# A change to a kernel

A Trainium2 kernel in raw Bass. Each change is traced through the code before it is run; then its result is given, and at the end why.

## The inputs

From the reference program:

~~~python
kernel_name = 'mk_sandwich_d1_jaxref_r8_2bfc5d'
~~~

The reference program's inputs, by name, type and shape:

~~~text
L0_attn_x: float32 [8, 512, 128]
L0_attn_wq: float32 [1, 128, 128]
L0_attn_wk: float32 [1, 128, 128]
L0_attn_wv: float32 [1, 128, 128]
L0_attn_wo: float32 [1, 128, 128]
L0_ffn_g1: float32 [128]
L0_ffn_g2: float32 [128]
L0_ffn_w_down: float32 [128, 64]
L0_ffn_wq: float32 [64, 64]
L0_ffn_wk: float32 [64, 64]
L0_ffn_wv: float32 [64, 64]
L0_ffn_w_up: float32 [64, 128]
L0_ffn_router_w: float32 [128, 8]
L0_ffn_w1: float32 [8, 128, 256]
L0_ffn_w2: float32 [8, 256, 128]
L0_ffn_w3: float32 [8, 128, 256]
~~~

## The kernel

This version passes the check below. Parts that the changes do not touch are left out, as marked.

~~~python
from contextlib import ExitStack
import concourse.bass as bass
from concourse import mybir
F32 = mybir.dt.float32
U32 = mybir.dt.uint32
BF16 = mybir.dt.bfloat16
ACT = mybir.ActivationFunctionType
ALU = mybir.AluOpType
AX = mybir.AxisListType.X
P = 128
NB = 8
T = 512
NT = T // P
D = 128
L = 64
H = 16
HD = L // H
R = 4
G = H // R
SLOTS = 8
NE = 8
F = 256
FH = F // P
EPS = 1e-5
SCALE_A = 1.0 / D
SCALE_B = HD ** -0.5
A_BLOCKS = (((0, 0), (1, 0), (2, 0), (3, 0)), ((1, 1), (2, 1), (3, 1), (3, 3)), ((2, 2), (3, 2)))
PV_STEPS = ("m_pv0", "m_pv1", "f_pv2", "f_pv3")
O_STEPS = ("m_o0", "f_o1", "f_o2", "f_o3")
MAX_JOBS = [(3, r, 1) for r in range(R)] + [(2, r, 1) for r in range(R)] + [(1, 0, 2), (1, 2, 2), (0, 0, R)]
PT_AT = {0: 0, 1: 512, 3: 896}
EXPS = R + 1
ORDER = {
# ... lines 34 to 59 left out
FILL_ORDER = {
# ... lines 61 to 72 left out
SECOND_ORDER = {
# ... lines 74 to 88 left out
LEAD_ORDER = {
# ... lines 90 to 111 left out
TRAIL_ORDER = {
    "PE": """
        m_x1_0 f_pv2 m_shift0 m_x1_1 m_x1_2 m_e00 m_e01 f_o1 m_x1_3 m_e02 m_x1_4 m_e03 m_x1_5 f_pv3 m_x1_6
        m_e04 m_x1_7 m_x1_8 m_x1_9 m_x1_10 m_x2_0 p_hT m_x2_1 m_shift1 m_x2_2 p_cT f_o2 m_e10 m_x2_3 p_qkv0
        f_o3 m_e11 m_x2_4 p_qkv1 m_e12 m_x2_5 f_oT m_x2_6 m_e13 m_x2_7 m_x2_8 f_up m_pv0 m_x2_9 m_x2_10
        m_x3_0 m_e14 m_shift2 m_x3_1 m_e20 m_x3_2 m_e21 m_x3_3 m_e22 m_x3_4 m_x3_5 f_tT m_e23 m_x3_6 p_k0
        m_x3_7 p_k1 f_logits m_e24 m_x3_8 m_pv1 m_o0 m_x3_9 p_q0 m_x3_10 p_q1 m_shift3 f_rank m_e30 p_x0
        p_x1 p_x2 p_x3 m_e31 p_x4 p_x5 p_x6 m_e32 p_x7 m_e33 p_x8 p_x9 m_e34 p_x10""",
    "ACT": """
        f_pv2 m_e00 m_e01 m_e02 m_e03 f_pv3 p_keep p_hT m_e04 p_cT m_e10 p_qkv0 m_e11 p_qkv1 f_oT f_sq m_e12
        m_pv0 m_e13 m_e14 m_e20 m_e21 p_slot0 f_tT p_slot1 m_e22 m_e23 p_slot2 m_pv1 p_q0 f_exp p_q1 m_e24
        m_e30 m_e31 m_e32 m_e33 m_e34""",
    "DVE": """
        m_cut0 m_x1_0 p_rnorm m_shift0 m_x1_1 m_x1_2 m_x1_3 m_x1_4 p_stats m_x1_5 f_o1 p_norm m_x1_6 m_x1_7
        p_ms m_x1_8 m_x1_9 m_x1_10 m_cut1 m_x2_0 m_shift1 m_x2_1 f_o2 m_x2_2 f_o3 m_x2_3 m_x2_4 m_x2_5
        m_x2_6 m_x2_7 f_up m_x2_8 m_x2_9 m_x2_10 m_cut2 m_x3_0 f_ms m_shift2 m_x3_1 p_rope p_cut m_x3_2
        m_x3_3 m_x3_4 m_x3_5 p_k0 p_k1 m_x3_6 f_logits m_x3_7 f_route0 f_route1 m_x3_8 f_route2 f_route3
        m_o0 m_x3_9 m_x3_10 m_cut3 m_shift3 f_at f_rank p_x0 p_x1 p_x2 p_x3 p_x4 f_count p_x5 p_x6 p_x7 p_x8
        p_x9 p_x10""",
    "POOL": """
        p_x1 p_rstd p_rs p_rope p_cut f_rs f_t0 p_slots f_t1 f_send0 f_send1 f_send2 f_send3 f_send4 f_send5
        f_send6 f_send7""",
    "SP": """
        p_rows""",
}
DRAIN_ORDER = {
    "PE": """
        m_x1_0 f_pv2 m_shift0 m_x1_1 m_x1_2 m_e00 m_e01 f_o1 m_x1_3 m_e02 m_x1_4 m_e03 m_x1_5 f_pv3 m_x1_6
        m_e04 m_x1_7 m_x1_8 m_x1_9 m_x1_10 m_x2_0 m_x2_1 m_shift1 m_x2_2 f_o2 m_e10 m_x2_3 f_o3 m_e11 m_x2_4
        m_e12 m_x2_5 f_oT m_x2_6 m_e13 m_x2_7 m_x2_8 f_up m_pv0 m_x2_9 m_x2_10 m_x3_0 m_e14 m_shift2 m_x3_1
        m_e20 m_x3_2 m_e21 m_x3_3 m_e22 m_x3_4 m_x3_5 f_tT m_e23 m_x3_6 m_x3_7 f_logits m_e24 m_x3_8 m_pv1
        m_o0 m_x3_9 m_x3_10 m_shift3 f_rank m_e30 m_e31 m_e32 m_e33 m_e34""",
    "ACT": """
        f_pv2 m_e00 m_e01 m_e02 m_e03 f_pv3 m_e04 m_e10 m_e11 f_oT f_sq m_e12 m_pv0 m_e13 m_e14 m_e20 m_e21
        f_tT m_e22 m_e23 m_pv1 f_exp m_e24 m_e30 m_e31 m_e32 m_e33 m_e34""",
    "DVE": """
        m_cut0 m_x1_0 m_shift0 m_x1_1 m_x1_2 plan0 m_x1_3 m_x1_4 m_x1_5 f_o1 m_x1_6 m_x1_7 m_x1_8 m_x1_9 m_x1_10
        m_cut1 m_x2_0 m_shift1 m_x2_1 f_o2 m_x2_2 f_o3 m_x2_3 m_x2_4 plan1 plan2 m_x2_5 m_x2_6 m_x2_7 f_up m_x2_8 m_x2_9
        m_x2_10 m_cut2 m_x3_0 f_ms m_shift2 m_x3_1 m_x3_2 m_x3_3 m_x3_4 m_x3_5 m_x3_6 f_logits m_x3_7
        f_route0 f_route1 m_x3_8 f_route2 f_route3 m_o0 m_x3_9 m_x3_10 m_cut3 m_shift3 f_at f_rank f_count""",
    "POOL": """
        f_rs f_t0 f_t1 f_send0 f_send1 f_send2 f_send3 f_send4 f_send5 f_send6 f_send7""",
    "SP": """
        """,
}
LAST_ORDER = {
    "PE": """
        tile f_pv2 tile f_o1 f_pv3 tile f_o2 f_o3 tile f_oT tile f_up tile tile tile f_tT tile f_logits
        tile tile f_rank tile tile tile tile plan tile tile tile tile tile tile tile tile tile""",
    "ACT": """
        tile f_pv2 tile f_pv3 tile tile f_oT tile tile f_sq tile tile f_tT tile tile tile f_exp
        tile tile tile tile tile tile tile tile tile tile tile tile tile""",
    "DVE": """
        tile plan3 tile f_o1 tile f_o2 f_o3 tile tile f_up tile f_ms tile tile tile f_logits f_route0 tile
        f_route1 f_route2 f_route3 f_at f_rank plan4 tile plan5 tile tile tile plan6 tile tile tile tile
        tile tile tile tile tile tile""",
    "POOL": """
        tile tile tile tile tile tile f_rs f_t0 f_t1 tile tile tile tile f_send0 f_send1 f_send2 tile f_send3 f_send4
        tile f_send5 f_send6 tile f_send7 tile tile tile tile tile tile tile tile tile tile tile tile""",
    "SP": """
        """,
}
LISTS = {"a": FILL_ORDER, "ap": SECOND_ORDER, "apm": LEAD_ORDER, "pmf": TRAIL_ORDER, "mf": DRAIN_ORDER, "f": LAST_ORDER}
def steps(stages, engine):
    return [s for s in LISTS.get(stages, ORDER)[engine].split() if s[0] in stages or s[:4] in ("warm", "tile", "plan")]
def is_max(job):
    return job[1:3] == "_x"
def max_name(g, n):
    return f"m_x{g}_{n}" if g else f"p_x{n}"
def jobs(stages):
    return [s for s in steps(stages, "PE") if "_e" not in s and s[:4] not in ("warm", "tile", "plan")]
NTOK = NB * T
TOP = 2
ROW = D + 2
REGION = NTOK + P
TILES = (TOP * NTOK + NE * (P - 1)) // P
SPARE = TILES - TOP * NTOK // P
FULL = NTOK // P
BUFS = 8
E_CREDIT = BUFS
SOON = 4
EARLY = SOON * NE - (NE - 1)
LATE = TILES - EARLY
POWS = 5
PADS_AT = 21
GROUPS = {0: EARLY, EARLY: 24, EARLY + 24: LATE - 24}
EARLY_PAD, LATE_PAD = -(-EARLY // 4) * 4, -(-LATE // 4) * 4
DIFF_AT, SEL_AT, PLACE_AT, ROUTE_OPS = 12, 13, 21, 23
CREDIT = 1
N_FIRST, N_SECOND, N_CONSTS, N_WEIGHTS, N_FILLS = 4, 6, 13, 2 + NE, 6
ROUND = float(1 << 23)
FINAL_AT = [41 + 5 * b for b in range(NB - 1)]
LOAD_AT, SUM_AT, STATS_AT, MEAN_AT, POW_AT, CENTRE_AT, OUT_AT, STORE_AT = 3, 1, 2, 3, 3, 4, 9, 20
def tiles_before_end_of(b):
    return EARLY + NE if b < SOON - 1 else NE * (b + 1) + NE - 1
def due(n, lag):
    b = (n - lag - FINAL_AT[0]) // 5
    return b if 0 <= b < NB - 1 and FINAL_AT[b] + lag == n else None
def left(lag):
    return [b for b in range(NB) if b == NB - 1 or FINAL_AT[b] + lag > TILES]
KZ_WORDS = 2 * G * R * T // 2
KZ_FIRST = KZ_WORDS // 4
class Tile:
    def __init__(self, u, c):
        self.u, self.c, self.n = u, c, BUFS * u + c
        self.buf, self.half, self.turn = c % BUFS, c % 2, u + c // BUFS
    def __add__(self, d):
        return Tile(self.u, self.c + d)
    def exists(self):
        return not isinstance(self.n, int) or 0 <= self.n < TILES
def tile_step(k, body, begin=lambda first, count: None):
    if k in GROUPS:
        begin(k, GROUPS[k])
    body(Tile(0, k - 2))
class Batch:
    def __init__(self, n, parity):
        self.n, self.parity, self.now = n, parity, n + 1
class Rings:
    def __init__(self, full, free, order, before):
        self.full, self.free, self.before = full, free, before
        self.order = ([j for j in order if is_max(j)], [j for j in order if not is_max(j)])
    def index(self, job):
        ring = not is_max(job)
        return self.order[ring].index(job) + self.before[ring][1]
    def bank(self, job):
        return self.index(job) % 2 + (0 if is_max(job) else 2)
    def turns(self, job):
        return self.index(job) // 2
    def count(self, job):
        return self.turns_before(self.bank(job)) + self.turns(job) + 1
    def turns_before(self, bank):
        return self.before[bank // 2][0]
def wait(eng, sem, value):
    if not (isinstance(value, int) and value <= 0):
        eng.wait_ge(sem, value)
def program(nc, x, wq_a, wk_a, wv_a, wo_a, g1, g2, w_down, wq_b, wk_b, wv_b, w_up, router_w,
            w1, w2, w3, cos_a, sin_a, cos_b, sin_b, ident_f, future, future_t, first_slot, region_at,
            full_tiles, tile_numbers, up_to, result_at, before, padding, out):
    with ExitStack() as ctx:
        def sb(name, shape, dt=F32):
            return ctx.enter_context(nc.sbuf_tensor(name, shape, dt))
        def ps(name, shape, dt=F32):
            return ctx.enter_context(nc.psum_tensor(name, shape, dt))
        def sem(name):
            return ctx.enter_context(nc.semaphore(name))
        wqkv_a = sb("wqkv_a_sb", [P, 3 * D])
        wo_sb = sb("wo_sb", [P, D])
        wdown_sb = sb("wdown_sb", [P, L])
        wqkv_b = sb("wqkv_b_sb", [L, 3 * L])
        wup_sb = sb("wup_sb", [L, D])
        router_sb = sb("router_sb", [P, NE])
        g1_sb = sb("g1_sb", [P, 1])
        g2_sb = sb("g2_sb", [P, 1])
        cos_a_sb = sb("cos_a_sb", [P, NT, D])
        sin_a_sb = sb("sin_a_sb", [P, NT, D])
        cos_b_sb = sb("cos_b_sb", [P, 2, NT, L])
        sin_b_sb = sb("sin_b_sb", [P, 2, NT, L])
        idf = sb("idf", [P, P])
        idb = sb("idb", [P, P], BF16)
        future_sb = sb("future_sb", [P, R, P], BF16)
# ... lines 272 to 281 left out
        a_qkv = sb("a_qkv_sb", [P, NT, 3 * D])
        a_work = sb("a_work", [P, 2, NT * 2 * D])
        a_m1, a_m2 = (a_work[:, n, :].rearrange("p (t a d) -> p t a d", t=NT, a=2) for n in range(2))
        a_qT = sb("a_qT_sb", [P, T])
        a_kT = sb("a_kT_sb", [P, T])
# ... lines 287 to 290 left out
        a_ri = sb("a_ri", [P, NT])
        a_pT = a_work[:, :, :].rearrange("p n w -> p (n w)")[:, 0:3 * T].rearrange("p (n w) -> p n w", n=3)
        p_st = sb("p_st", [P, NT, 6])
        p_mv = sb("p_mv", [P, NT, 2])
        p_ve = sb("p_ve", [P, NT])
        p_rstd = sb("p_rstd", [P, NT])
        p_m1 = sb("p_m1", [P, NT])
        p_m2 = sb("p_m2", [P, NT])
        p_ms = sb("p_ms", [P, NT])
        p_rs = sb("p_rs", [P, NT])
        p_hT = sb("p_hT_sb", [P, T])
        p_cT = sb("p_cT_sb", [L, T])
        p_qk = sb("p_qk", [P, 2, NT, L])
        p_t1 = sb("p_t1", [P, 2, NT, L])
        h0 = p_t1[:, :, :, :].rearrange("p a t l -> p (a t l)").rearrange("p (t d) -> p t d", t=NT)
        p_t2 = sb("p_t2", [P, 2, NT, L])
        part1 = sb("part1", [P, 2, NT * H, HD], BF16)
        part2 = sb("part2", [P, 2, NT * H, HD], BF16)
        part3 = sb("part3", [P, 2, NT * H, HD], BF16)
        q_rows = sb("q_rows", [P, 2, NT, H, SLOTS, HD], BF16)
        k_rows = sb("k_rows", [P, NT, H, SLOTS, HD], BF16)
        k_all = sb("k_all", [P, G, T], BF16)
        kz = sb("kz", [P, 2, G, R, T], BF16)
        qT1 = sb("qT1", [P, 2, G, T], BF16)
        v_pad = sb("v_pad", [P, 2, NT, H, HD + 1])
        nmax = sb("nmax", [P, NT, H])
        qT2 = sb("qT2", [P, 2, T], BF16)
        pT = sb("pT", [P, 2, EXPS, 2 * T])
        oT_g = sb("oT_g", [P, 2, T])
        inv = sb("inv", [P, 2, NT, R])
        o_tok = sb("o_tok", [P, NT, L])
        oT_sb = sb("oT_sb", [L, T])
        m_sq = sb("m_sq", [P, NT])
        m_ms = sb("m_ms", [P, NT])
        m_rs = sb("m_rs", [P, NT])
        m_row = sb("m_row", [P, TOP, NT, ROW])
        m_tT = sb("m_tT", [P, T])
        slot_sb = sb("slot_sb", [P, NT, NE])
        region_sb = sb("region_sb", [P, NT, NE])
        before_sb = sb("before_sb", [P, P], BF16)
        ones = sb("ones", [P, P], BF16)
        result_sb = sb("result_sb", [P, TOP, NT])
        lgs = sb("lgs", [P, NT, NE])
        lg2 = sb("lg2", [P, NT, NE])
        e_tmp = sb("e_tmp", [P, NT, NE])
        top = sb("top", [P, NT, 5])
        hot = sb("hot", [P, TOP, NT, NE])
        sel = sb("sel", [P, NT, NE], BF16)
        sel_sum = sb("sel_sum", [P, NE])
        sel_before = sb("sel_before", [P, NT + 1, NE], BF16)
        totals = sb("totals", [P, NB + 1, NE])
        row_of = sb("row_of", [P, 2])
        place = sb("place", [P, NT, NE])
        place2 = sb("place2", [P, TOP, NT, NE])
        place_f = sb("place_f", [P, TOP, NT])
        place_u = sb("place_u", [P, TOP, NT], U32)
        def carve(tensor, shapes):
            views, at = [], 0
            for shape in shapes:
                size, names = 1, " ".join(f"d{n}" for n in range(len(shape)))
                for n in shape:
                    size *= n
                view = tensor[:, at:at + size]
                views.append(view.rearrange(f"p ({names}) -> p {names}",
                                            **{f"d{n}": v for n, v in enumerate(shape)}))
                at += -(-size // 4) * 4
            return views
        kz_words = kz[:, :, :, :, :].rearrange("p a g r t -> p a (g r t)").bitcast(F32)
        [w13] = carve(kz_words[:, 0, :], [[NE, 2 * F]])
        [w2_sb] = carve(a_p[:, :, :].rearrange("p t k -> p (t k)"), [[NE, FH, D]])
        x_rows, x_T, gate_col, pad_f, pad_uf, read_early, read_late = carve(
            a_qkv[:, :, :].rearrange("p t d -> p (t d)"),
            [[BUFS, ROW], [2, D], [BUFS], [NE], [NE], [2, EARLY_PAD], [2, LATE_PAD]])
        silu, hid, hid_T = carve(a_work[:, :, :].rearrange("p n w -> p (n w)"), [[2, F]] * 3)
        [y_rows] = carve(k_rows[:, :, :, :, :].rearrange("p t h s d -> p (t h s d)").bitcast(F32), [[BUFS, D]])
        [le] = carve(a_qT[:, :], [[NB, NE, NE]])
        up_to_sb, tiles_up, bound, lens, sums_at, ends, from_end, at_end = carve(
            a_kT[:, :], [[NE, NE], [(NB + 1) * NE], [(NB + 1) * NE], [NB * NE], [NB], [NB * NE + 1], [NB * NE + 2],
                         [NB * NE + 1]])
        change, parts_of, sums, tile_row, tile_at, tile_soon, whole, taken, within, shares = carve(
            a_xT[:, :], [[2, NB * NE + 1], [2, NB * NE + 1], [2], [1], [2], [2], [NE], [NE], [SOON * NE + 1],
                         [SOON * NE]])
        yin = [half.rearrange("p (n t d) -> p n t d", n=TOP, t=NT)
               for flat, count in ((kz_words[:, 1, :], 4),
                                   (q_rows[:, :, :, :, :, :].rearrange("p a t h s d -> p (a t h s d)").bitcast(F32), 2),
                                   (qT1[:, :, :, :].rearrange("p a g t -> p (a g t)").bitcast(F32), 2))
               for half in (flat[:, n * TOP * NT * D:(n + 1) * TOP * NT * D] for n in range(count))]
        pad_u, soon_u, early_u, late_u = (v.bitcast(U32) for v in (pad_uf, tile_soon, read_early, read_late))
        masks_in = pT[:, 0, 0, 0:3 * P].rearrange("p (n k) -> p n k", n=3)
        future_in, future_t_in, before_in = (masks_in[:, n, :] for n in range(3))
        dest = sb("dest", [P, BUFS], U32)
        token_rows = nc.dram_tensor("token_rows", (NE * REGION + SPARE * P, ROW), F32).ap()
        tile_table = nc.dram_tensor("tile_table", (2, EARLY), U32).ap()
        result_rows = nc.dram_tensor("result_rows", (TOP * NTOK + (NE + SPARE) * P, D), F32).ap()
        small = ps("small", [P, 4, T])
        wide = ps("wide", [P, 2, 2 * T])
        small_full = [sem(f"small_full{i}") for i in range(4)]
        small_free = [sem(f"small_free{i}") for i in range(4)]
        wide_full = [sem(f"wide_full{i}") for i in range(2)]
        wide_free = [sem(f"wide_free{i}") for i in range(2)]
        first_in = sem("first_in")
        second_in = sem("second_in")
        masks_done = sem("masks_done")
        consts_in = sem("consts_in")
        weights_in = sem("weights_in")
        fills = sem("fills")
        half_done = sem("half_done")
        x_first = sem("x_first")
        x_rest = sem("x_rest")
        names = ["a_stats", "a_var", "a_vareps", "a_rstd", "a_xn", "a_rope1_q", "a_rope1_k", "a_rope_q",
                 "a_rope_k", "a_nmax", "a_nbias",
                 "a_inv", "a_rstats", "a_rvar", "a_rvareps", "a_rrstd", "a_rn", "x1_ready",
                 "p_stats", "p_var", "p_vareps", "p_rstd", "p_h0", "p_kept", "p_w1", "p_w2", "p_ms", "p_rs",
                 "p_rope1", "p_rope", "p_part1", "p_rest1", "p_part2", "p_rest2", "p_part3", "p_rows", "p_qrows",
                 "sq_done", "m_ms", "m_rs", "m_t"]
        names += ["q_" + n for n in ("rope1", "rope", "part1", "rest1", "part2", "rest2", "part3")]
        S = {n: sem("s_" + n) for n in names}
        kz_in = sem("kz_in")
        route = sem("route")
        sent = sem("sent")
        tables_done = sem("tables_done")
        tiles_placed = sem("tiles_placed")
        tiles_read = sem("tiles_read")
        pads_done = sem("pads_done")
        spare_in = sem("spare_in")
        tables_in = sem("tables_in")
        pad_in = sem("pad_in")
        x_in = [sem(f"x_in{i}") for i in range(BUFS)]
        y_out = [sem(f"y_out{i}") for i in range(BUFS)]
        xT_full, xT_free, h_full, e_silu, hid_done, hT_full, hT_free, y_full, y_free, dest_done = (
            sem("e_" + n) for n in ("xT_full", "xT_free", "h_full", "silu", "hid_done", "hT_full", "hT_free",
                                    "y_full", "y_free", "dest_done"))
        yin_in = [sem(f"yin_in{i}") for i in range(NB)]
        pair_sum = sem("pair_sum")
        y_sum = sem("y_sum")
        soon_placed = sem("soon_placed")
        soon_out = sem("soon_out")
        soon_in = sem("soon_in")
        rows_at = sem("rows_at")
        cut = sem("cut")
        inv_done = sem("inv_done")
        filled = sem("filled")
        ones_set = sem("ones_set")
        top_exp = sem("top_exp")
# ... lines 435 to 443 left out
        FIRST = ("a", "ap", "apm", "apmf")
        LOOP = "apmf"
        LAST = ("pmf", "mf", "f")
        LOOPED = (len(FIRST), NB)
        def jobs_before(i):
            before = [j for k in range(i) for j in jobs((*FIRST, *[LOOP] * (NB - len(FIRST)), *LAST)[k])]
            maxima = sum(map(is_max, before))
            return [(n // 2, n % 2) for n in (maxima, len(before) - maxima)]
        def iterations(eng, body):
            def one(stages, i, parity, before):
                batch = {s: Batch(i - n, (parity - n) % 2) if s in stages else None for n, s in enumerate("apmf")}
                body(stages, batch["a"], batch["p"], batch["m"], batch["f"],
                     Rings(small_full, small_free, jobs(stages), before))
# ... lines 457 to 474 left out
        def wide_turns(m, w):
            return m.n * (G * EXPS // 2) + (w // 2 + CREDIT)
        def read_table(eng, table, first, count, top_value):
            return nc.values_load_multi_w_load_instructions(
                table[0:1, first:first + count], (eng.engine,), min_val=0, max_val=top_value,
                skip_runtime_bounds_check_because="the tables are built within these bounds")[1]
        def read_tiles(eng, kind, first, count, top_value):
            table, at = (early_u, first) if first < EARLY else (late_u, first - EARLY)
            return enumerate(read_table(eng, table[:, kind, :], at, count, top_value), first)
        def y_bank(tile):
            return wide[:, 1, T:T + D] if tile.n < EARLY else small[:, 2 + tile.half, 0:D]
        def first(batch):
            return isinstance(batch.n, int) and batch.n == 0
        def in_fill(batch):
            return isinstance(batch.n, int) and batch.n < 2
        def p_in_fill(batch):
            return isinstance(batch.n, int) and batch.n == 0
        def rotate_p(eng, ring, p, kinds, chain):
            if first(p):
                eng.wait_ge(fills, N_FILLS)
                eng.wait_ge(consts_in, 16 * N_CONSTS)
            for j in ("p_qkv0", "p_qkv1"):
                eng.wait_ge(small_free[ring.bank(j)], ring.count(j))
# ... lines 498 to 520 left out
        def rotate_a(eng, ring, a, kind):
            if first(a):
                eng.wait_ge(second_in, 16 * N_SECOND)
            for j in ("a_qkv2", "a_qkv3"):
                eng.wait_ge(small_free[ring.bank(j)], ring.count(j))
# ... lines 526 to 535 left out
        def held(eng, sem_, value):
            value = value if isinstance(value, int) else eng.compute_val(value)
            eng.wait_ge(half_done, 1)
            wait(eng, sem_, value)
        @block.sync
        def _(sp):
            def load_x(n, loaded):
                sp.dma_start(x1[:, n, :, :], x[n].rearrange("(t p) d -> p t d", p=P)).then_inc(loaded, 16)
# ... lines 544 to 563 left out
            def body(stages, a, p, m, f, ring):
                for step in steps(stages, "SP"):
                    if step == "p_rows":
                        if first(p):
                            sp.wait_ge(fills, N_FILLS)
                        c = sp.compute_val(ring.count("p_k1"))
                        sp.wait_ge(half_done, 1)
                        sp.wait_ge(small_free[ring.bank("p_k1")], c)
                        for r in range(R):
                            sp.dma_start(kz[32 * r:32 * r + 32, p.parity, :, r, :],
                                         k_all[32 * r:32 * r + 32, :, :]).then_inc(kz_in, 16)
# ... lines 575 to 591 left out
            def load_rows(tile):
                if tile.exists():
                    sp.wait_ge(xT_full, tile.n + (E_CREDIT + 1 - BUFS))
                    sp.wait_ge(dest_done, tile.n + (E_CREDIT + 1 - BUFS))
                    sp.dma_start(x_rows[:, tile.buf, :], token_rows[bass.ds(rows[tile.c], P), :])\
                        .then_inc(x_in[tile.buf], 16)
            def read_rows(first, count):
                rows.update(read_tiles(sp, 0, first, count, NE * REGION + (SPARE - 1) * P))
            def load_results(b, half):
                if half == 0:
                    for i in range(BUFS):
                        sp.wait_ge(y_out[i], 16 * len(range(i, tiles_before_end_of(b), BUFS)))
                part = slice(half * NT // 2, (half + 1) * NT // 2)
                for n in range(TOP):
                    at = n * NTOK + b * T
                    rows_ = result_rows[at:at + T, :].rearrange("(p t) d -> p t d", t=NT)
                    sp.dma_start(yin[b][:, n, part, :], rows_[:, part, :]).then_inc(yin_in[b], 16)
            def store(b, half):
                rows_ = out[b].rearrange("(t p) d -> p t d", p=P)
                part = slice(half * NT // 2, (half + 1) * NT // 2)
                sp.wait_ge(final_out, NT * b + (half + 1) * NT // 2)
                sp.dma_start(rows_[:, part, :], x1[:, b, part, :]).then_inc(out_done, 16)
            def batch_step(n):
                for half in range(2):
                    if due(n, STORE_AT + half) is not None:
                        store(due(n, STORE_AT + half), half)
                    if due(n, LOAD_AT + half) is not None:
                        load_results(due(n, LOAD_AT + half), half)
            def body_of_step(s):
                load_rows(s + 2)
                batch_step(s.n)
            def write_pads():
                sp.wait_ge(pads_done, 1)
                for e, row in enumerate(read_table(sp, pad_u, 0, NE, NE * REGION - P)):
                    sp.dma_start(token_rows[bass.ds(row, P), :], padding[e]).then_inc(pad_in, 16)
# ... lines 627 to 649 left out
        def _(pe):
            def keep_warm(count):
                for _ in range(count):
                    pe.matmul(wide[:, 1, T:2 * T], ones[:, :], ones[:, :].unsqueeze(1).to_broadcast([P, NT, P]),
                              start=True, stop=True)
            def take(ring, job, after=(), alone=False):
                need = {ring.bank(job): ring.turns(job)}
                for j in after:
                    need[ring.bank(j)] = max(need.get(ring.bank(j), 0), ring.turns(j) + 1)
                for bank, turns in need.items():
                    (held if alone else wait)(pe, small_free[bank], ring.turns_before(bank) + turns)
                return small[:, ring.bank(job), :]
            def full(ring, job, last):
                last.then_inc(small_full[ring.bank(job)], 1)
# ... lines 664 to 697 left out
            def transposes(ring, job, source, rows, ident, after=(), alone=False):
                bank = take(ring, job, after, alone)
                for t in range(NT):
                    last = pe.transpose(bank[0:rows, t * P:(t + 1) * P], source(t), ident)
                full(ring, job, last)
# ... lines 703 to 716 left out
            def body(stages, a, p, m, f, ring):
                for step in steps(stages, "PE"):
# ... lines 719 to 724 left out
                    elif step == "a_xT":
                        if first(a):
                            pe.wait_ge(first_in, 16 * N_FIRST)
                        pe.wait_ge(S["a_xn"], a.now)
                        transposes(ring, step, lambda t: a_xn[:, t, :], P, idf[:, :])
# ... lines 730 to 756 left out
                    elif step == "a_oT":
                        if first(a):
                            pe.wait_ge(second_in, 16 * N_SECOND)
                        bank = take(ring, step, ["a_p0", "a_p1", "a_p2"])
                        for k, (n, at) in enumerate(((0, 0), (1, 0), (2, 0), (1, 3 * P))):
# ... lines 762 to 771 left out
                    elif step == "p_hT":
                        if first(p):
                            pe.wait_ge(fills, N_FILLS)
                            pe.wait_ge(consts_in, 16 * N_CONSTS)
                        pe.wait_ge(S["p_h0"], p.now)
                        transposes(ring, step, lambda t: h0[:, t, :], P, idf[:, :])
# ... lines 778 to 834 left out
                    elif step == "f_tT":
                        pe.wait_ge(S["m_t"], TOP * f.n + 1)
                        transposes(ring, step, lambda t: m_row[:, 0, t, 0:D], P, idf[:, :])
                    elif step == "f_logits":
                        bank = take(ring, step, ["f_tT"])
# ... lines 840 to 858 left out
            def read_experts(first, count):
                if first == 0:
                    pe.wait_ge(soon_in, 16 * 2)
                    pe.wait_ge(weights_in, 16 * N_WEIGHTS)
                    for w in range(2):
                        pe.wait_ge(wide_free[w], CREDIT + NB * G * EXPS // 2)
                        pe.wait_ge(small_free[w], last_count[w])
                elif first == EARLY:
                    pe.wait_ge(tables_done, 1)
                experts.update(read_tiles(pe, 1, first, count, NE - 1))
            def turn_plan():
                for bank in (2, 3):
                    pe.wait_ge(small_free[bank], last_count[bank])
                pe.wait_ge(tiles_placed, 1)
                for n in range(2):
                    last = pe.transpose(small[0:1, 2, n * P:n * P + LATE], tile_at[0:LATE, n:n + 1], idf[0:LATE, 0:LATE])
                last.then_inc(tiles_read, 1)
            def turn_rows(tile):
                pe.wait_ge(x_in[tile.buf], 16 * (tile.turn + 1))
                pe.wait_ge(xT_free, tile.n + E_CREDIT)
                pe.transpose(wide[:, 0, T:T + P], x_rows[:, tile.buf, 0:D], idf[:, :]).then_inc(xT_full, 1)
            def hidden(tile):
                e = experts[tile.c]
                pe.wait_ge(xT_free, tile.n + (E_CREDIT + 1))
                pe.wait_ge(hid_done, tile.n + (E_CREDIT - 1))
                pe.matmul(wide[:, tile.half, 0:T], x_T[:, tile.half, :], w13[:, e, :],
                          start=True, stop=True).then_inc(h_full, 1)
            def turn_hidden(tile):
                pe.wait_ge(hid_done, tile.n + (E_CREDIT + 1))
                pe.wait_ge(hT_free, tile.n + (E_CREDIT - 1))
                for h in range(FH):
                    last = pe.transpose(small[:, tile.half, h * P:(h + 1) * P], hid[:, tile.half, h * P:(h + 1) * P],
                                        idf[:, :])
                last.then_inc(hT_full, 1)
            def down(tile):
                e = experts[tile.c]
                pe.wait_ge(hT_free, tile.n + (E_CREDIT + 1))
                pe.wait_ge(y_free, tile.n + E_CREDIT - (0 if tile.n < EARLY else 1))
                for h in range(FH):
                    last = pe.matmul(y_bank(tile), hid_T[:, tile.half, h * P:(h + 1) * P],
                                     w2_sb[:, e, h, :], start=(h == 0), stop=(h == FH - 1))
                last.then_inc(y_full, 1)
            def body_of_step(s):
                for part, tile in ((turn_rows, s + 2), (hidden, s + 1), (turn_hidden, s), (down, s + -1)):
                    if tile.exists():
                        part(tile)
# ... lines 905 to 910 left out
        def _(act):
            def evacuate(ring, job, out_, in_=None, scale=1.0):
                b = small[:, ring.bank(job), :]
                act.wait_ge(small_full[ring.bank(job)], ring.count(job))
                act.activation(out_, b if in_ is None else in_(b), ACT.Copy, scale=scale)\
                   .then_inc(small_free[ring.bank(job)], 1)
            def body(stages, a, p, m, f, ring):
                for step in steps(stages, "ACT"):
# ... lines 919 to 939 left out
                    elif step == "p_hT":
                        if first(p):
                            act.wait_ge(fills, N_FILLS)
                            act.wait_ge(consts_in, 16 * N_CONSTS)
                        evacuate(ring, step, p_hT[:, :], scale=g1_sb[:, 0:1])
                    elif step == "p_keep":
# ... lines 946 to 985 left out
                    elif step == "f_sq":
                        act.wait_ge(small_free[ring.bank("f_up")], ring.count("f_up"))
                        wait(act, sent, 16 * TOP * NT * f.n)
                        for t in range(NT):
                            last = act.activation(m_row[:, 0, t, 0:D], res[:, f.n, t, :], ACT.Square,
                                                  accum_out=m_sq[:, t:t + 1])
                        last.then_inc(S["sq_done"], 1)
# ... lines 993 to 999 left out
            def rows_turned(tile):
                act.wait_ge(xT_full, tile.n + (E_CREDIT + 1))
                act.wait_ge(h_full, tile.n + (E_CREDIT - 1))
                act.activation(x_T[:, tile.half, :], wide[:, 0, T:T + P], ACT.Copy, scale=g2_sb[:, 0:1])\
                   .then_inc(xT_free, 1)
            def silu_of(tile):
                act.wait_ge(h_full, tile.n + (E_CREDIT + 1))
                act.wait_ge(hid_done, tile.n + (E_CREDIT - 1))
                act.activation(silu[:, tile.half, :], wide[:, tile.half, 0:F], ACT.Silu).then_inc(e_silu, 1)
            def hidden_turned(tile):
                act.wait_ge(hT_full, tile.n + (E_CREDIT + 1))
                act.wait_ge(y_full, tile.n + (E_CREDIT - 1))
                act.activation(hid_T[:, tile.half, :], small[:, tile.half, 0:F], ACT.Copy).then_inc(hT_free, 1)
            def centre(b, t):
                if t == 0:
                    act.wait_ge(final_var, b + 1)
                nmean = (a_nb, p_m2)[b % 2]
                act.activation(yin[b][:, 1, t, :], yin[b][:, 0, t, :], ACT.Identity, bias=nmean[:, t:t + 1])\
                   .then_inc(final_centred, 1)
            def batch_step(n):
                for t in range(NT):
                    if due(n, CENTRE_AT + t) is not None:
                        centre(due(n, CENTRE_AT + t), t)
            def body_of_step(s):
                if (s + 2).exists():
                    rows_turned(s + 2)
                batch_step(s.n)
                for part, tile in ((silu_of, s + 1), (hidden_turned, s)):
                    if tile.exists():
                        part(tile)
# ... lines 1030 to 1032 left out
            act.activation(q_words, ones[:, 0:1].to_broadcast([P, 2 * NT * H * SLOTS * HD // 2]), ACT.Copy, scale=0.0)\
               .then_inc(fills, 1)
            iterations(act, body)
            for k in (*early, *range(EARLY, TILES + 3)):
# ... lines 1037 to 1042 left out
        def _(pool):
            def rsqrt(out_, in_, need, value, done):
                pool.wait_ge(need, value)
                pool.tensor_tensor(out_, in_, neg_half[:, :], ALU.pow).then_inc(done, 1)
            def clear_keys(lo, hi):
                words = kz[:, :, :, :, :].rearrange("p a g r t -> p (a g r t)").bitcast(F32)
                pool.memset(words[:, lo:hi], 0.0).then_inc(fills, 1)
            def body(stages, a, p, m, f, ring):
                for step in steps(stages, "POOL"):
# ... lines 1052 to 1086 left out
                    elif step[:3] == "f_t":
                        n = int(step[-1])
                        if n == 0:
                            pool.wait_ge(S["m_rs"], f.now)
                        pool.tensor_tensor(m_row[:, n, :, 0:D], res[:, f.n, :, :],
                                           m_rs[:, :].unsqueeze(2).to_broadcast([P, NT, D]),
                                           ALU.mult).then_inc(S["m_t"], 1)
                    elif step[:6] == "f_send":
# ... lines 1095 to 1098 left out
                        pool.indirect_dma_start(token_rows[:, :],
                                                bass.IndirectOffsetOnAxis(ap=place_u[:, n, t:t + 1], axis=0),
                                                m_row[:, n, t, :], None).then_inc(sent, 16)
                    else:
                        raise ValueError(step)
            def send_result(tile):
                if tile.exists():
                    held(pool, y_free, tile.n + (E_CREDIT + 1))
                    pool.indirect_dma_start(result_rows[:, :],
                                            bass.IndirectOffsetOnAxis(ap=dest[:, tile.buf:tile.buf + 1], axis=0),
                                            y_rows[:, tile.buf, :], None).then_inc(y_out[tile.buf], 16)
            def invert(b):
                ve, rstd = ((a_ve, a_rstd), (p_ve, p_rstd))[b % 2]
                pool.wait_ge(final_var, b + 1)
                if b >= 2:
                    pool.wait_ge(final_out, NT * (b - 1))
                pool.tensor_tensor(rstd[:, :], ve[:, :], neg_half[:, :], ALU.pow).then_inc(final_pow, 1)
            def body_of_step(s):
                send_result(s + -1)
                b = due(s.n, POW_AT)
                if b is not None and b < POWS:
                    invert(b)
            early = iter(range(EARLY))
            for s in (*wide_full, *wide_free):
                pool.sem_inc(s, CREDIT)
            for s in (xT_full, xT_free, h_full, e_silu, hid_done, hT_full, hT_free, y_full, y_free, dest_done):
                pool.sem_inc(s, E_CREDIT)
            pool.memset(neg_half[:, :], -0.5).then_inc(half_done, 1)
            clear_keys(0, KZ_FIRST)
            pool.wait_ge(half_done, 1)
            iterations(pool, body)
            for k in (*early, *range(EARLY, TILES + 3)):
                tile_step(k, body_of_step)
            for b in range(POWS, NB):
                invert(b)
        @block.vector
        def _(dve):
            def empty(ring, job, ins):
                ins.then_inc(small_free[ring.bank(job)], 1)
            def await_job(ring, job):
                dve.wait_ge(small_full[ring.bank(job)], ring.count(job))
                return small[:, ring.bank(job), :]
            def norm_stats(src, st, mv, ve, now, stats, var, vareps):
                for t in range(NT):
                    last = dve.bn_stats(st[:, t, :], src(t))
                last.then_inc(stats, 1)
                held(dve, stats, now)
                for t in range(NT):
                    last = dve.bn_aggr(mv[:, t, :], st[:, t, :])
                last.then_inc(var, 1)
                dve.wait_ge(var, now)
                dve.tensor_scalar(ve[:, :], mv[:, :, 1], EPS, None, ALU.add).then_inc(vareps, 1)
            def normalise(dst, src, mv, rstd, done):
                for t in range(NT):
                    last = dve.tensor_scalar(dst(t), src(t), mv[:, t, 0:1], rstd[:, t:t + 1],
                                             ALU.subtract, ALU.mult)
                last.then_inc(done, 1)
            def max_job(m, ring, g, n):
                job = max_name(g, n)
                tile, r0, heads = MAX_JOBS[n]
                bank = await_job(ring, job)
                ins = dve.tensor_reduce(nmax[:, tile, g * R + r0:g * R + r0 + heads],
                                        bank[:, 0:heads * (tile + 1) * P].rearrange("p (h k) -> p h k", h=heads),
                                        AX, ALU.max, negate=True)
                empty(ring, job, ins)
                if (g, n) == (0, len(MAX_JOBS) - 1):
                    dve.wait_ge(small_free[ring.bank(job)], ring.count(job))
            def masks():
                dve.wait_ge(first_in, 16 * N_FIRST)
                dve.wait_ge(second_in, 16 * N_SECOND)
                dve.tensor_copy(idb[:, :], idf[:, :])
                dve.tensor_copy(before_sb[:, :], before_in)
                dve.tensor_copy(future_sb[:, :, :], future_in.unsqueeze(1).to_broadcast([P, R, P]))
                dve.tensor_copy(future_T[:, :, :], future_t_in.unsqueeze(1).to_broadcast([P, 2, P]))\
                   .then_inc(masks_done, 1)
            def clear():
                dve.memset(ones[:, :], 1.0).then_inc(ones_set, 1)
                dve.memset(k_rows[:, :, :, :, :].rearrange("p t h s d -> p (t h s d)").bitcast(F32), 0.0).then_inc(filled, 1)
                dve.memset(v_pad[:, :, :, :, :].rearrange("p a t h c -> p (a t h c)"), 0.0).then_inc(filled, 1)
                dve.wait_ge(filled, 2)
                dve.memset(k_rows[:, :, :, 6, 0:2].rearrange("p t h c -> p (t h) c"), 1.0).then_inc(fills, 1)
                dve.memset(totals[:, 0, :], 0.0)
                dve.memset(sel_before[:, :, :], 0.0).then_inc(fills, 1)
                dve.memset(v_pad[:, :, :, :, HD].rearrange("p a t h -> p (a t h)"), 1.0).then_inc(fills, 1)
            def place_results():
                for n, t in [(n, t) for n in range(TOP) for t in range(NT)][::-1]:
                    last = dve.tensor_scalar(result_sb[:, n, t:t + 1], result_sb[:, 0, 0:1], float(NT),
                                             float(n * NTOK + t), ALU.mult, ALU.add)
                last.then_inc(rows_at, 1)
            routed = [0]
            def then(f, ins):
                routed[0] += 1
                ins.then_inc(route, 1)
                dve.wait_ge(route, ROUTE_OPS * f.n + routed[0])
            def find_top(f, n, scores, parts=range(5)):
                wide_of = lambda c: top[:, :, c:c + 1].to_broadcast([P, NT, NE])
                ops = (
                    lambda: dve.tensor_reduce(top[:, :, n], scores[:, :, :], AX, ALU.max),
                    lambda: dve.tensor_tensor(e_tmp[:, :, :], scores[:, :, :], wide_of(n), ALU.is_equal),
                    lambda: dve.tensor_tensor(e_tmp[:, :, :], e_tmp[:, :, :], slot_sb[:, :, :], ALU.mult),
                    lambda: dve.tensor_reduce(top[:, :, 2], e_tmp[:, :, :], AX, ALU.max),
                    lambda: dve.tensor_tensor(hot[:, n, :, :], slot_sb[:, :, :], wide_of(2), ALU.is_equal))
                for k in parts:
                    then(f, ops[k]())
            def body(stages, a, p, m, f, ring):
                for step in steps(stages, "DVE"):
                    if step == "tile":
                        tile_step(next(early), body_of_step)
                    elif step[:4] == "plan":
                        plan(step)
                    elif step == "a_stats":
                        if first(a):
                            dve.wait_ge(x_first, 16)
                        else:
                            dve.wait_ge(x_rest, 16 * (NB - 1))
                        norm_stats(lambda t: x1[:, a.n, t, :], a_st, a_mv, a_ve, a.now,
                                   S["a_stats"], S["a_var"], S["a_vareps"])
                    elif step == "a_norm":
                        dve.wait_ge(S["a_rstd"], a.now)
                        normalise(lambda t: a_xn[:, t, :], lambda t: x1[:, a.n, t, :], a_mv, a_rstd, S["a_xn"])
                        if first(a):
                            masks()
                    elif step == "p_rope":
                        if p_in_fill(p):
                            rotate_p(dve, ring, p, slice(0, 1), "q_")
                    elif step == "p_cut":
                        if p_in_fill(p):
                            cut_p(dve, p, slice(0, 1), "q_")
                    elif step == "a_rope":
                        if in_fill(a):
                            rotate_a(dve, ring, a, "q")
                            rotate_a(dve, ring, a, "k")
                    elif step == "a_kT":
                        empty(ring, step, dve.tensor_copy(a_kT[:, :], await_job(ring, step)))
                    elif step[:3] == "a_s":
                        t = int(step[-1])
                        bank = await_job(ring, step)
                        dve.tensor_reduce(a_nm[:, t:t + 1], bank[:, 0:(t + 1) * P], AX, ALU.max, negate=True)\
                           .then_inc(S["a_nmax"], 1)
                        dve.wait_ge(S["a_nmax"], NT * a.n + t + 1)
                        dve.tensor_scalar(a_nb[:, t:t + 1], a_nm[:, t:t + 1], SCALE_A, None, ALU.mult)\
                           .then_inc(S["a_nbias"], 1)
                    elif step == "a_p1":
                        empty(ring, step, dve.tensor_copy(a_pT[:, 1, :], await_job(ring, step)))
                    elif step == "a_r":
                        dve.wait_ge(small_free[ring.bank("a_s3")], ring.count("a_s3"))
                        dve.reciprocal(a_ri[:, :], a_sum[:, :]).then_inc(S["a_inv"], 1)
                        bank = await_job(ring, "a_r")
                        dve.wait_ge(S["a_inv"], a.now)
                        ins = dve.tensor_tensor(a_xn[:, :, :], bank.rearrange("p (t d) -> p t d", t=NT),
                                                a_ri[:, :].unsqueeze(2).to_broadcast([P, NT, D]), ALU.mult)
                        empty(ring, "a_r", ins)
                    elif step == "a_rstat":
# ... lines 1252 to 1332 left out
                    elif step == "f_at":
                        wait(dve, sent, 16 * TOP * NT * f.n)
                        if first(f):
                            dve.wait_ge(consts_in, 16 * N_CONSTS)
                            dve.tensor_copy(row_of[:, 0:1], result_sb[:, 0, 0:1])
                            dve.tensor_scalar(row_of[:, 1:2], result_sb[:, 0, 0:1], float(EARLY), None, ALU.add)
                            place_results()
                            dve.wait_ge(rows_at, 1)
                        then(f, dve.tensor_copy(m_row[:, :, :, D], result_sb[:, :, :]))
                        then(f, dve.tensor_scalar(result_sb[:, :, :], result_sb[:, :, :], float(T), None, ALU.add))
                        dve.wait_ge(top_exp, f.now)
                        then(f, dve.tensor_scalar(top[:, :, 4], top[:, :, 3], 1.0, None, ALU.add))
                        then(f, dve.reciprocal(m_row[:, 0, :, D + 1], top[:, :, 4]))
                        then(f, dve.tensor_tensor(m_row[:, 1, :, D + 1], top[:, :, 3], m_row[:, 0, :, D + 1], ALU.mult))
                    elif step == "f_rank":
                        bank = await_job(ring, step)
# ... lines 1349 to 1367 left out
            def table(ins):
                count[0] += 1
                ins.then_inc(table_step, 1)
                dve.wait_ge(table_step, count[0])
            by_batch = lambda v: v.rearrange("p (b e) -> p b e", e=NE)
            def round_up(lo, hi):
                up = tiles_up[:, lo * NE:hi * NE]
                table(dve.tensor_scalar(up, totals[:, lo:hi, :].rearrange("p b e -> p (b e)"), (P - 1) / 2, 1.0 / P,
                                        ALU.add, ALU.mult))
                table(dve.tensor_scalar(up, up, ROUND, None, ALU.add))
                table(dve.tensor_scalar(up, up, ROUND, None, ALU.subtract))
            def limit(lo, hi, by, op):
                table(dve.tensor_tensor(by_batch(bound[:, lo * NE:hi * NE]), by_batch(tiles_up[:, lo * NE:hi * NE]),
                                        by.unsqueeze(1).to_broadcast([P, hi - lo, NE]), op))
            def place_ends(lo, hi):
                n = hi - lo
                table(dve.tensor_tensor(lens[:, lo * NE:hi * NE], bound[:, (lo + 1) * NE:(hi + 1) * NE],
                                        bound[:, lo * NE:hi * NE], ALU.subtract))
                table(dve.tensor_tensor(le[:, lo:hi, :, :],
                                        by_batch(lens[:, lo * NE:hi * NE]).unsqueeze(2).to_broadcast([P, n, NE, NE]),
                                        up_to_sb[:, :, :].unsqueeze(1).to_broadcast([P, n, NE, NE]), ALU.mult))
                at = by_batch(ends[:, 1 + lo * NE:1 + hi * NE])
                dve.tensor_reduce(sums_at[:, lo:hi], by_batch(bound[:, lo * NE:hi * NE]), AX, ALU.add)
                table(dve.tensor_reduce(at, le[:, lo:hi, :, :], AX, ALU.add))
                table(dve.tensor_tensor(at, at, sums_at[:, lo:hi].unsqueeze(2).to_broadcast([P, n, NE]), ALU.add))
# ... lines 1393 to 1406 left out
            def plan(part):
# ... lines 1408 to 1433 left out
                elif part == "plan4":
                    table(dve.tensor_tensor(pad_f[:, :], totals[:, NB, :], region_sb[:, 0, :], ALU.add))
                    dve.tensor_copy(pad_u[:, :], pad_f[:, :]).then_inc(pads_done, 1)
                    round_up(NB, NB + 1)
                    limit(NB, NB + 1, taken[:, :], ALU.max)
# ... lines 1439 to 1446 left out
            def take_dest(tile):
                dve.wait_ge(x_in[tile.buf], 16 * (tile.turn + 1))
                wait(dve, y_out[tile.buf], 16 * tile.turn)
                dve.tensor_copy(gate_col[:, tile.buf:tile.buf + 1], x_rows[:, tile.buf, D + 1:D + 2])
                dve.tensor_copy(dest[:, tile.buf:tile.buf + 1], x_rows[:, tile.buf, D:D + 1]).then_inc(dest_done, 1)
            def gated(tile):
                dve.wait_ge(e_silu, tile.n + (E_CREDIT + 1))
                dve.wait_ge(hT_full, tile.n + (E_CREDIT - 1))
                dve.tensor_tensor(hid[:, tile.half, :], silu[:, tile.half, :], wide[:, tile.half, F:2 * F], ALU.mult)\
                   .then_inc(hid_done, 1)
            def result(tile):
                dve.wait_ge(y_full, tile.n + (E_CREDIT + 1))
                dve.tensor_scalar(y_rows[:, tile.buf, :], y_bank(tile),
                                  gate_col[:, tile.buf:tile.buf + 1], None, ALU.mult).then_inc(y_free, 1)
            stats = ((a_st, a_mv, a_ve, a_rstd, a_nb), (p_st, p_mv, p_ve, p_rstd, p_m2))
            def add_pair(b):
                dve.wait_ge(yin_in[b], 16 * TOP * 2)
                dve.tensor_tensor(yin[b][:, 0, :, :], yin[b][:, 0, :, :], yin[b][:, 1, :, :], ALU.add).then_inc(pair_sum, 1)
            def add_kept(b):
                dve.wait_ge(pair_sum, b + 1)
                dve.tensor_tensor(yin[b][:, 0, :, :], yin[b][:, 0, :, :], res[:, b, :, :], ALU.add).then_inc(y_sum, 1)
            def take_stats(b):
                st = stats[b % 2][0]
                dve.wait_ge(y_sum, b + 1)
                for t in range(NT):
                    last = dve.bn_stats(st[:, t, :], yin[b][:, 0, t, :])
                last.then_inc(final_stats, 1)
            def mean_and_var(b):
                st, mv, ve, _, nmean = stats[b % 2]
                dve.wait_ge(final_stats, b + 1)
                for t in range(NT):
                    last = dve.bn_aggr(mv[:, t, :], st[:, t, :])
                last.then_inc(final_mean, 1)
                dve.wait_ge(final_mean, b + 1)
                dve.tensor_scalar(nmean[:, :], mv[:, :, 0], -1.0, None, ALU.mult)
                dve.tensor_scalar(ve[:, :], mv[:, :, 1], EPS, None, ALU.add).then_inc(final_var, 1)
            def finish(b):
                rstd = stats[b % 2][3]
                dve.wait_ge(final_pow, b + 1)
                for t in range(NT):
                    dve.wait_ge(final_centred, NT * b + t + 1)
                    dve.scalar_tensor_tensor(out=x1[:, b, t, :], in0=yin[b][:, 1, t, :], scalar=rstd[:, t:t + 1],
                                             in1=x1[:, b, t, :], op0=ALU.mult, op1=ALU.add).then_inc(final_out, 1)
            FINAL = ((add_pair, 0), (add_kept, SUM_AT), (take_stats, STATS_AT), (mean_and_var, MEAN_AT), (finish, OUT_AT))
            def batch_step(n):
                for part, lag in FINAL:
                    if due(n, lag) is not None:
                        part(due(n, lag))
            def body_of_step(s):
                if (s + 2).exists():
                    take_dest(s + 2)
                batch_step(s.n)
                for part, tile in ((gated, s + 1), (result, s + -1)):
                    if tile.exists():
                        part(tile)
# ... lines 1502 to 1514 left out
def tables():
    import numpy as np
    def by_tile(a):
        return np.ascontiguousarray(a.reshape(NT, P, -1).transpose(1, 0, 2))
# ... lines 1519 to 1529 left out
    cos_b = np.tile(np.repeat(cos, 2, 1), (1, H))
    sin_b = np.tile(np.stack([-sin, sin], -1).reshape(T, HD), (1, H))
# ... lines 1532 to 1535 left out
    e, tiles_ = np.arange(NE), np.ones((NT, 1))
    padding = np.zeros((NE + SPARE, P, ROW), f32)
    padding[:, :, D] = TOP * NTOK + np.arange((NE + SPARE) * P).reshape(NE + SPARE, P)
    result_at = (np.arange(TOP)[None, :, None] * NTOK + np.arange(NT)[None, None, :] * P
# ... lines 1540 to 1546 left out
INPUTS = ["L0_attn_x", "L0_attn_wq", "L0_attn_wk", "L0_attn_wv", "L0_attn_wo", "L0_ffn_g1", "L0_ffn_g2",
          "L0_ffn_w_down", "L0_ffn_wq", "L0_ffn_wk", "L0_ffn_wv", "L0_ffn_w_up", "L0_ffn_router_w",
          "L0_ffn_w1", "L0_ffn_w2", "L0_ffn_w3"]
def kernel(**inputs):
# ... lines 1551 to 1556 left out
    args = [nc.dram_tensor(n, a.shape, mybir.dt.from_np(a.dtype), kind="ExternalInput").ap()
            for n, a in arrays.items()]
    out = nc.dram_tensor("out", (NB, T, D), F32, kind="ExternalOutput").ap()
# ... lines 1560 to 1563 left out
~~~

## The check

Each version is built for the chip and then run in the instruction-level simulator with its race detector on. The run must end, and the outputs must be finite and agree with the reference within bounds. A version can fail by a data race, a semaphore race, a deadlock, NaN or inf, wrong values, a read of memory that it has not written, or a refusal by the build. The simulator fills memory that was never written with NaN and refuses most reads of bytes that still belong to an earlier tile. The race detector takes semaphore waits and drains, with what follows from them, as order. Queue order serves between TensorE's matmuls and transposes, except in the row-tile case below; on another engine it does not order a compute instruction's write after an earlier compute instruction's read, whatever the distance. It also counts as data races, when nothing orders them, two engines on one PSUM bank and 32-partition quadrant, reads included; two matmuls from different row tiles of one tiling mode into one bank and quadrant; and two Pool instructions in which different Q7 cores both read or both write the same 16 partitions, the cores being counted from each operand's start partition. A wait on an engine's compute instruction covers its earlier compute instructions. Most reads of SBUF or PSUM bytes last written under another tensor's name are refused, padding included.

## Change 1, to the kernel above

~~~diff
--- before.py
+++ after.py
@@ -182,7 +182,7 @@
     return [s for s in steps(stages, "PE") if "_e" not in s and s[:4] not in ("warm", "tile", "plan")]
 NTOK = NB * T
 TOP = 2
-ROW = D + 2
+ROW = D + 16
 REGION = NTOK + P
 TILES = (TOP * NTOK + NE * (P - 1)) // P
 SPARE = TILES - TOP * NTOK // P
@@ -198,7 +198,7 @@
 EARLY_PAD, LATE_PAD = -(-EARLY // 4) * 4, -(-LATE // 4) * 4
 DIFF_AT, SEL_AT, PLACE_AT, ROUTE_OPS = 12, 13, 21, 23
 CREDIT = 1
-N_FIRST, N_SECOND, N_CONSTS, N_WEIGHTS, N_FILLS = 4, 6, 13, 2 + NE, 6
+N_FIRST, N_SECOND, N_CONSTS, N_WEIGHTS, N_FILLS = 4, 6, 13, 2 + NE, 7
 ROUND = float(1 << 23)
 FINAL_AT = [41 + 5 * b for b in range(NB - 1)]
 LOAD_AT, SUM_AT, STATS_AT, MEAN_AT, POW_AT, CENTRE_AT, OUT_AT, STORE_AT = 3, 1, 2, 3, 3, 4, 9, 20
@@ -358,10 +358,10 @@
         kz_words = kz[:, :, :, :, :].rearrange("p a g r t -> p a (g r t)").bitcast(F32)
         [w13] = carve(kz_words[:, 0, :], [[NE, 2 * F]])
         [w2_sb] = carve(a_p[:, :, :].rearrange("p t k -> p (t k)"), [[NE, FH, D]])
-        x_rows, x_T, gate_col, pad_f, pad_uf, read_early, read_late = carve(
+        x_rows, gate_col, pad_f, pad_uf, read_early, read_late = carve(
             a_qkv[:, :, :].rearrange("p t d -> p (t d)"),
-            [[BUFS, ROW], [2, D], [BUFS], [NE], [NE], [2, EARLY_PAD], [2, LATE_PAD]])
-        silu, hid, hid_T = carve(a_work[:, :, :].rearrange("p n w -> p (n w)"), [[2, F]] * 3)
+            [[BUFS, ROW], [BUFS], [NE], [NE], [2, EARLY_PAD], [2, LATE_PAD]])
+        silu, hid, hid_T, x_T = carve(a_work[:, :, :].rearrange("p n w -> p (n w)"), [[2, F]] * 3 + [[2, D]])
         [y_rows] = carve(k_rows[:, :, :, :, :].rearrange("p t h s d -> p (t h s d)").bitcast(F32), [[BUFS, D]])
         [le] = carve(a_qT[:, :], [[NB, NE, NE]])
         up_to_sb, tiles_up, bound, lens, sums_at, ends, from_end, at_end = carve(
@@ -1178,6 +1178,7 @@
                 dve.wait_ge(filled, 2)
                 dve.memset(k_rows[:, :, :, 6, 0:2].rearrange("p t h c -> p (t h) c"), 1.0).then_inc(fills, 1)
                 dve.memset(totals[:, 0, :], 0.0)
+                dve.memset(m_row[:, :, :, D + 2:ROW].rearrange("p n t c -> p (n t) c"), 0.0).then_inc(fills, 1)
                 dve.memset(sel_before[:, :, :], 0.0).then_inc(fills, 1)
                 dve.memset(v_pad[:, :, :, :, HD].rearrange("p a t h -> p (a t h)"), 1.0).then_inc(fills, 1)
             def place_results():
~~~

### Trace

1. The hunks in order.
- `ROW` goes from 130 to 144. This touches `m_row`, `x_rows`, `token_rows`, `padding`, the `f_send` scatter, `load_rows` and `write_pads`.
- `N_FILLS` goes from 6 to 7. This touches every wait on `fills`.
- `x_T` leaves the carve of `a_qkv` and joins the carve of `a_work`. The later views in `a_qkv` shift.
- A new VectorE memset in `clear` zeroes `m_row[:, :, :, 130:144]` and increments `fills` by 1.

2. Does the `a_qkv` carve fit? The tensor holds 4 × 384 = 1536 words. `TILES` = (8192 + 1016) // 128 = 71, `EARLY` = 25, `LATE` = 46, so the pads are 28 and 48. `x_rows` takes 8 × 144 = 1152 words, at 0..1151. Then `gate_col` starts at 1152, `pad_f` at 1160, `pad_uf` at 1168, `read_early` at 1176..1231, `read_late` at 1232..1327. That leaves 208 words spare. All views stay under the name `a_qkv_sb`, and stage "a" ended three iterations before the tiles begin.

3. Does the `a_work` carve fit? It holds 2 × 1024 = 2048 words. `silu`, `hid` and `hid_T` take 512 each, to 1535; `x_T` takes 1536..1791. No overlap among the four.

4. Who writes `x_T` before it is read? `rows_turned` writes `x_T[:, tile.half, :]` and increments `xT_free`; `hidden` waits `xT_free >= tile.n + 9`. With credit 8, tile 0 needs one write, tile 35 needs 36, tile 70 needs 71. Reuse of a half is guarded by `act.wait_ge(h_full, tile.n + (E_CREDIT - 1))`: tile 2 needs 9, the matmul of tile 0. Write and read share the name `a_work`.

5. Is the new home of `x_T` free of older accesses? Words 1536..1791 lie in `a_m2` (1024..2047), beyond `a_pT` (0..1535), so the earlier users are the rotations of stage "a". The bodies of `rotate_a` and of the "a" steps are partly left out. By the printed lines, the first write follows `xT_full >= 9`, hence `turn_rows` on TensorE, which sits in queue after every "a" matmul and after waits on routing results of later stages. `hid_T`, also written by ScalarE, already occupies 1024..1535 of the same `a_m2` under that chain, and the rotation's results were consumed by TensorE long before. The waits carry the order.

6. The count on `fills`. Printed increments: three in `clear`, one from the `q_words` activation, one from `clear_keys(0, KZ_FIRST)`: five. The constant was 6; `clear_keys(0, KZ_FIRST)` clears only a quarter of `kz`, so the sixth belongs to the remaining call, in left-out lines. The new memset makes seven, and all printed waits use `N_FILLS`, so each waits for the full total. No partial count can be met by different increments in the printed lines.

7. Is the memset legal? SBUF, fp32, VectorE. The view `p n t c -> p (n t) c` merges n (step 576) and t (step 144, count 4): 4 × 144 = 576, so it is 8 runs of 14 words inside the row of 1152. Its neighbours write `totals` and `sel_before`, other tensors.

8. Does anything else write columns 130..143? `f_sq` and `f_t` write `0:D`; `f_at` writes `D` and `D + 1`. None overlaps, so the memset is the only writer.

9. Is the memset ordered before the read by `f_send`, which now reads `m_row[:, n, t, :]` at 144 words? The waits of `f_send` (lines 1095 to 1098) are left out. The scatter also reads `place_u` and columns `D`, `D + 1`, written by VectorE in `f_at` and `f_rank`, so it must wait on those VectorE instructions. They come after `clear` on the same engine, and a wait on an engine's compute instruction covers its earlier compute instructions. The memset is covered.

10. Are DRAM rows fully written? `token_rows` rows come from the scatter (144 words, all written) or from `padding[e]`, built as `np.zeros((NE + SPARE, P, ROW))`, which follows `ROW`. The spare-tile load is left out. `load_rows` copies 144 words to 144 words, 576 bytes a row. Readers take `0:D`, `D:D + 1` and `D + 1:D + 2`, unchanged; zeros in the tail feed nothing.

11. Space. `m_row` grows by 2 × 4 × 14 × 4 = 448 bytes per partition. Several allocations are left out, so the total cannot be formed; the growth is small.

12. Weighing. No fault follows from the printed lines. The riskiest new access is the wider `f_send` read of columns 130..143, closed by the new memset and the later VectorE waits. Residual risks are SBUF space and a left-out use of `fills` or of the row width. The version should pass.

Verdict before the run: it passes the check (chance of passing: 87 in 100).

### Result

The version passed the check. It also gave the right result on a Trainium2 chip.

## Why change 1 passed

A near version read memory that it had not written, or went out of bounds:

~~~text
RuntimeError: Attempt to read data for sbuf tensor m_row (id: 72) accessed memory that's partially uninitialized
~~~

From that version to this one:

~~~diff
--- before.py
+++ after.py
@@ -199,5 +199,5 @@
 DIFF_AT, SEL_AT, PLACE_AT, ROUTE_OPS = 12, 13, 21, 23
 CREDIT = 1
-N_FIRST, N_SECOND, N_CONSTS, N_WEIGHTS, N_FILLS = 4, 6, 13, 2 + NE, 6
+N_FIRST, N_SECOND, N_CONSTS, N_WEIGHTS, N_FILLS = 4, 6, 13, 2 + NE, 7
 ROUND = float(1 << 23)
 FINAL_AT = [41 + 5 * b for b in range(NB - 1)]
@@ -1179,4 +1179,5 @@
                 dve.memset(k_rows[:, :, :, 6, 0:2].rearrange("p t h c -> p (t h) c"), 1.0).then_inc(fills, 1)
                 dve.memset(totals[:, 0, :], 0.0)
+                dve.memset(m_row[:, :, :, D + 2:ROW].rearrange("p n t c -> p (n t) c"), 0.0).then_inc(fills, 1)
                 dve.memset(sel_before[:, :, :], 0.0).then_inc(fills, 1)
                 dve.memset(v_pad[:, :, :, :, HD].rearrange("p a t h -> p (a t h)"), 1.0).then_inc(fills, 1)
~~~

The change holds because every word of the wider row has a writer. With `ROW = D + 16`, `f_send` scatters `m_row[:, n, t, :]`, 144 words. `f_sq` and `f_t` write `0:D`; `f_at` writes `D` and `D + 1`. Columns 130..143, 14 words in each of 8 rows, are written only by `dve.memset(m_row[:, :, :, D + 2:ROW]..., 0.0)`. With `ROW = D + 2` no such tail existed.

The near version lacks that memset, and its message names `m_row` as "partially uninitialized". It names no instruction; the reader is likely the `f_send` scatter, the only printed access that reads `m_row` beyond column `D + 1`. The deciding rule comes from the check and the message: most reads may not cover unwritten bytes, even bytes that feed no result.

The memset also increments `fills`, so `N_FILLS` rises from 6 to 7 and the printed waits still ask for the full total. The memset with `N_FILLS` at 6 is not run.

Printed readers of `x_rows` take only `0:D`, `D:D + 1` and `D + 1:D + 2`, so the unwritten tail would likely not alter outputs on a chip; not run.

The trace in hindsight. Steps 8 and 9 decided it: they found the memset to be the only writer of columns 130..143 and named the `f_send` read as the risk, which fits the near version's message on `m_row`.

Step 5 rested on the partly left-out `rotate_a` and "a" steps. Step 6 guessed the source of the sixth `fills` increment. Step 9 inferred the waits of `f_send`, the writer of `place_u` and the place of the `clear` call. Step 10 left the spare-tile load unseen; step 11 could not form the total.

The pass settles SBUF space, the total of 7 on `fills`, the order of memset and scatter, and the new home of `x_T`; the source of the sixth increment stays unprinted.

To carry over. When a row that a DMA copies whole is widened with padding, list the writer of each column and check that the new columns are written, and ordered, before the first copy. Where the new fill increments a counted semaphore, check that the total waited for rises with it.
